# A change to a kernel

A Trainium2 kernel in raw Bass. Each change is traced through the code before it is run; then its result is given, and at the end why.

## The inputs

From the reference program:

~~~python
kernel_name = 'mk_flamingo_gated_d1_seqx_r2_9a1a53'
~~~

The reference program's inputs, by name, type and shape:

~~~text
x: float32 [8, 512, 512]
ctx_1024: float32 [8, 512, 512]
g_xattn: float32 [1]
g_ffn: float32 [1]
L0_xattn_w_sim: float32 [1536]
L0_xattn_b_sim: float32 [1]
L0_xattn_W_qv: float32 [2048, 512]
L0_xattn_b_qv: float32 [512]
L0_ffn_Wq: float32 [512, 512]
L0_ffn_Wk: float32 [512, 512]
L0_ffn_Ws: float32 [512, 40]
L0_ffn_Wd: float32 [512, 40]
L0_ffn_Wv: float32 [5, 512, 64]
L0_ffn_Wo: float32 [5, 64, 512]
~~~

## The kernel

This version passes the check below. Parts that the changes do not touch are left out, as marked.

~~~python
from contextlib import ExitStack
import concourse.bass as bass
from concourse import mybir
F32 = mybir.dt.float32
F32R = mybir.dt.float32r
I32 = mybir.dt.int32
BF16 = mybir.dt.bfloat16
ALU = mybir.AluOpType
ACT = mybir.ActivationFunctionType
AX_X = mybir.AxisListType.X
P = 128
EPS = 1e-5
# ... lines 13 to 46 left out
def cross_attention(nc, x, ctx, ctx_t, g_xattn, w_sim, w_sim_cols, b_sim, w_qv, b_qv, x1, x1_norm):
    B, T, D = x.shape
    NT, ND = T // P, D // P
    assert NT == ND == 4
    with ExitStack() as mem:
# ... lines 52 to 504 left out
        def _(pe):
# ... lines 506 to 551 left out
                    pe.wait_ge(b_dve, b * 6 + 3)
                    pe.matmul(ps_b[:, 0:1], ones[0:1, :], gmax[:], start=True, stop=True).then_inc(b_pe, 1)
                elif step == 2:
                    pe.wait_ge(bexp_ready, b + 1)
                    pe.matmul(ps_b[:, 0:1], ones[:], bsum[:], start=True, stop=True).then_inc(b_pe, 1)
                else:
                    pe.wait_ge(b_dve, b * 6 + 6)
                    for t in range(NT):
                        last = pe.matmul(ps_b[:, t * P:(t + 1) * P], batt[:, t:t + 1].broadcast_to([P, P]), ident[:],
                                         start=True, stop=True)
                    last.then_inc(b_pe, 1)
            def feats(b, t, part):
                out = ps_f[:, t % 2, :]
                cols = slice(t * P, (t + 1) * P)
                if part == 0:
                    if t >= 2:
                        pe.wait_ge(x1_ready, b * NT + t - 1)
                    pe.wait_ge(ht_lo, b * ND + ND)
                    pe.wait_ge(w_lo, ND)
                    product(out, lambda l, k: h_t2[:, l, k, cols], lambda r, k: wh[:, r, k, :], True, False)
                elif part == 1:
                    pe.wait_ge(eh_lo, b * ND + ND)
                    pe.wait_ge(w_lo, 2 * ND)
                    product(out, lambda l, k: eh_t2[:, l, k, cols], lambda r, k: weh[:, r, k, :], False, False)
                else:
                    pe.wait_ge(wec_lo, b * ND + ND)
                    pe.wait_ge(et_lo, b * ND + ND)
                    product(out, lambda l, k: e_t2[:, l, k, cols], lambda r, k: wec[:, r, k, :], False,
                            True).then_inc(feat_ps, 1)
            LAST_FEATS = [(2, 2), (3, 0), (3, 1), (3, 2)]
            def first_feats(b, more):
                for k in range(ND):
                    attend(b, k)
                    row_weights(b, k)
                for n, (t, part) in enumerate([(0, 0), (1, 0), (0, 1), (1, 1), (0, 2), (1, 2)]):
                    feats(b, t, part)
                    if more and n >= 2:
                        turn_e(b + 1, n - 2)
                for part in range(2):
                    feats(b, 2, part)
            def softmax(b, first):
                scores(b, 0)
                for t in range(NT):
                    if not first:
                        feats(b - 1, *LAST_FEATS[t])
                    elif t + 1 < NT:
                        scores(b, t + 1)
                    turn_a(b, t)
                    if not first and t + 1 < NT:
                        scores(b, t + 1)
            for t in range(NT):
                turn_e(0, t)
            softmax(0, True)
            with pe.Fori(0, B - 1) as b:
                first_feats(b, True)
                softmax(b + 1, False)
            first_feats(B - 1, False)
            for t, part in LAST_FEATS:
                feats(B - 1, t, part)
def expert_attention(nc, x1, x1_norm, g_ffn, wq, wk, w_vsd, wo, out):
    B, T, D = x1.shape
    NT, ND = T // P, D // P
    H, DH = 8, 64
    NV = wo.shape[0]
    E = NV // DH
    NL = H * E
    NX = NV + 2 * NL
    PAIRS = H // 2
    KZ = -(-NV // P)
    SCALE = float(DH) ** -0.5
    assert NT == ND == 4 and 2 * DH == P and w_vsd.shape[1] == NX and wq.shape[1] == D and H * DH == D
    SHARED = KZ * P - NV
    def tile_at(k):
        return min(k * P, NV - P)
    STEPS = H * NT
    LAG = 2
    SPLIT_LAG = LAG + 1
    PV_AT = [NT + LAG + 1, NT + LAG + 2, NT + LAG + 3, NT + LAG + 3]
    SUM_AT = PV_AT[-1] + 1
    TURN_O_AT = SUM_AT + NT + 3
# ... lines 632 to 653 stand in the diff
        for what in PLAN.get(n, []) + PLAN.get(n - STEPS, []):
            if what[2] == 0:
                ORDER.append(what[:2])
    assert len(ORDER) % RING == 0 and all(n < CUT for what in ORDER[-RING:] for n in PLAN if what + (0,) in PLAN[n])
    def bank_of(what):
        return ORDER.index(what) % RING
    def ended(n):
        return [what[:2] for what in PLAN.get(n, []) if what[0] not in "qk" or what[2] == PARTS - 1]
    with ExitStack() as mem:
        def sb(name, shape, dt=F32):
            return mem.enter_context(nc.sbuf_tensor(name, shape, dt))
        def sem(name):
            return mem.enter_context(nc.semaphore(name + "_2"))
        ident = sb("ident_2", [P, P])
        gate = sb("gate_2", [P, 1])
        gate_raw = sb("gate_raw_2", [P, 1])
        wq2 = sb("wq2", [P, 2, ND, D], F32R)
        wk2 = sb("wk2", [P, 2, ND, D], F32R)
        wx2 = sb("wx2", [P, 2, ND, NX], F32R)
        wo2 = sb("wo2", [P, 2, KZ, D], F32R)
        stage = sb("stage_2", [P, NT, D])
        y_t2 = sb("y_t2", [P, 2, ND, T], F32R)
        q_nat = sb("q_nat", [P, 2, T], F32R)
        q_st = sb("q_st", [P, 2, 2, 2, T], F32R)
        k_st = sb("k_st", [P, 2, 2, T], F32R)
        xv = sb("xv", [P, NT, E, DH])
        logits = sb("logits", [P, 2, NT * H, E])
        beaten = sb("beaten", [P, 2 * NT * H, E, E], BF16)
        rank = logits[:].rearrange("p s g e -> p (s g) e")
        pick = sb("pick", [P, 2, NT, H, E])
        sig = sb("sig", [P, NT * H, E])
        coef = sb("coef", [P, H, NT, E])
        v_acc = sb("v_acc", [P, 2, NT, 2, DH])
        v_tmp = sb("v_tmp", [P, NT, 2, DH])
        v_st = sb("v_st", [P, 4, NT, 2, DH], F32R)
        probs = sb("probs", [P, 2, T])
        pt2 = sb("pt2", [P, 2, 2, NT, T], F32R)
        o_tmp = sb("o_tmp", [P, T])
        o_t = sb("o_t", [P, T])
        attn = sb("attn", [P, NT, 2, DH])
        z = sb("z", [P, NT, NV])
        z_tmp = sb("z_tmp", [P, NT, E, DH])
        z_t2 = sb("z_t2", [P, 2, KZ, T], F32R)
        x_res = sb("x_res", [P, NT, D])
        norm = sb("norm", [P, 2, NT])
        nmax = sb("nmax_2", [P, STEPS])
        den = sb("den_2", [P, H, NT])
        rden = sb("rden_2", [P, H, NT])
        ps_s = mem.enter_context(nc.psum_tensor("ps_s_2", [P, 2, T], F32))
        ps_p = mem.enter_context(nc.psum_tensor("ps_p_2", [P, 2, NT, P], F32))
        ps_o = mem.enter_context(nc.psum_tensor("ps_o_2", [P, T], F32))
        ps_r = mem.enter_context(nc.psum_tensor("ps_r_2", [P, RING, D], F32))
        gate_loaded = sem("gate_loaded")
        cleared = sem("cleared")
        ident_ready = sem("ident_ready")
        gate_ready = sem("gate_ready")
        x1_loaded = sem("x1_loaded")
        xres_loaded = sem("xres_loaded")
        out_stored = sem("out_stored")
        w_loaded = {name: [sem(f"{name}_loaded{k}") for k in range(KZ if name == "wo" else ND)]
                    for name in ("wq", "wk", "wx", "wo")}
        w_hi = {name: sem(name + "_hi") for name in ("wq", "wk", "wx", "wo")}
        w_lo = {name: sem(name + "_lo") for name in ("wq", "wk", "wx", "wo")}
        norm_ready = sem("norm_ready")
        y_dve = sem("y_dve")
        y_act = sem("y_act")
        yt_ps = sem("yt_ps")
        yt_hi = sem("yt_hi")
        yt_lo = sem("yt_lo")
        ex_ps = sem("ex_ps")
        xv_ready = sem("xv_ready")
        logits_ready = sem("logits_ready")
        compared = sem("compared")
        gates = sem("gates")
        sig_exp = sem("sig_exp")
        pick_ready = sem("pick_ready")
        mask_ready = sem("mask_ready")
        q_ps = sem("q_ps")
        q_hi = sem("q_hi")
        q_lo = sem("q_lo")
# ... lines 734 to 781 left out
        COMPARISONS = 2 * (E - 1)
        V_STEPS = 2 * E - 1
# ... lines 784 to 787 left out
        def mix_product(eng, done, tiles, b, h):
            p, a = h // 2, h % 2
            zv = z[:, tiles, :].rearrange("p t (e k) -> p t e k", e=E)
            if a == 0:
                eng.wait_ge(attn_ready, b * PAIRS + p + 1)
            eng.wait_ge(coef_ready, b * PAIRS + p + 1)
            if h:
                eng.wait_ge(done, b * Z_STEPS + 2 * h - 1)
            shape = [P, tiles.stop - tiles.start, E, DH]
            eng.tensor_tensor(z_tmp[:, tiles] if h else zv, attn[:, tiles, a, :].unsqueeze(2).broadcast_to(shape),
                              coef[:, h, tiles, :].unsqueeze(3).broadcast_to(shape), ALU.mult).then_inc(done, 1)
        def mix_sum(eng, done, tiles, b, h):
            if h:
                zv = z[:, tiles, :].rearrange("p t (e k) -> p t e k", e=E)
# ... lines 802 to 807 left out
        def _(sp):
# ... lines 809 to 812 left out
            def spread_q(b, p):
                sp.wait_ge(q_lo, b * PAIRS + p + 1)
# ... lines 815 to 835 left out
            for n, (name, k) in enumerate(WEIGHT_TILES):
# ... lines 837 to 856 left out
        def _(pool):
# ... lines 858 to 866 left out
            def mix_values(b, p, first=False):
                count = (b * PAIRS + p) * V_STEPS
# ... lines 869 to 871 left out
                if p >= 2 or not first:
                    pool.wait_ge(v_lo, b * PAIRS + p - 1)
                acc = v_acc[:, p % 2]
                shape = [P, NT, 2, DH]
                for e in range(E):
# ... lines 877 to 899 left out
            for p in range(PAIRS):
                mix_pair(B - 1, p)
        @block.scalar
        def _(act):
# ... lines 904 to 914 left out
            def scores_exp(b, n, first):
                act.wait_ge(nmax_ready, b * STEPS + n + 1)
                if n >= 2 or not first:
                    act.wait_ge(pt_ps, b * STEPS + n - 1)
                act.activation(probs[:, n % 2, :], ps_s[:, n % 2, :], ACT.Exp, bias=nmax[:, n:n + 1],
                               accum_out=den[:, n // NT, n % NT:n % NT + 1]).then_inc(p_exp, 1)
            def probs_hi(b, n, first):
                h, t = n // NT, n % NT
                act.wait_ge(pt_ps, b * STEPS + n + 1)
                if t == 0 and (h >= 2 or not first):
                    act.wait_ge(o_ps, b * H + h - 1)
                act.activation(pt2[:, h % 2, 0, :, t * P:(t + 1) * P], ps_p[:, n % 2], ACT.Copy).then_inc(pt_hi, 1)
            def value_hi(b, p, first):
                act.wait_ge(v_steps, (b * PAIRS + p + 1) * V_STEPS)
                if p >= 2 or not first:
                    act.wait_ge(o_ps, b * H + 2 * p - 2)
                act.activation(pair_values(p, 0), v_acc[:, p % 2], ACT.Copy).then_inc(v_hi, 1)
            def out_half(b, h, first):
                act.wait_ge(o_ps, b * H + h + 1)
                if h or not first:
                    act.wait_ge(o_ready, b * H + h)
                act.activation(o_tmp[DH:P, :], ps_o[0:DH, :], ACT.Copy).then_inc(o_half, 1)
            def part_hi(b, name, n, first):
                ps = ps_r[:, bank_of((name, n)), :]
                if name == "turn_y":
                    act.wait_ge(yt_ps, b * NT + n + 1)
                    if n == 0 and not first:
                        act.wait_ge(k_ps, b * PAIRS)
                    act.activation(y_t2[:, 0, :, n * P:(n + 1) * P], ps.rearrange("p (k t) -> p k t", k=ND),
                                   ACT.Copy).then_inc(yt_hi, 1)
                elif name == "experts":
                    act.wait_ge(ex_ps, b * NT + n + 1)
                    if n == 0 and not first:
                        act.wait_ge(v_steps, b * PAIRS * V_STEPS)
                        act.wait_ge(mask_ready, b)
                    act.activation(logits[:, :, n * H:(n + 1) * H, :],
                                   ps[:, NV:NX].rearrange("p (s h e) -> p s h e", s=2, h=H),
                                   ACT.Copy).then_inc(logits_ready, 1)
                    act.activation(xv[:, n], ps[:, 0:NV].rearrange("p (e k) -> p e k", e=E),
                                   ACT.Copy).then_inc(xv_ready, 1)
                elif name == "q":
                    act.wait_ge(q_ps, b * PAIRS + n + 1)
                    if n:
                        act.wait_ge(q_spread[(n - 1) % 2], b * (PAIRS * 32) + ((n - 1) // 2 + 1) * 64)
                    elif not first:
                        act.wait_ge(q_spread[1], b * (PAIRS * 32))
                    act.activation(q_nat[:, 0, :], ps, ACT.Copy, scale=SCALE).then_inc(q_hi, 1)
                elif name == "k":
                    act.wait_ge(k_ps, b * PAIRS + n + 1)
                    for a in range(2):
                        own = head_rows(a)
                        act.activation(k_st[own, n % 2, a, :], ps[own, :], ACT.Copy).then_inc(k_hi, 1)
                elif name == "turn_o":
                    act.wait_ge(to_ps, b * PAIRS + n + 1)
                    if n:
                        act.wait_ge(z_dve, b * Z_STEPS + 4 * n - 1)
                        act.wait_ge(z_pool, b * Z_STEPS + 4 * n - 1)
                    act.activation(attn[:], ps.rearrange("p (t a k) -> p t a k", t=NT, a=2),
                                   ACT.Copy).then_inc(attn_ready, 1)
                elif name == "turn_z":
                    act.wait_ge(zt_ps, b * KZ + n + 1)
                    act.activation(z_t2[:, 0, n, :], ps, ACT.Copy).then_inc(zt_hi, 1)
            def step(b, n, first=False):
                for h in range(H):
                    if n == NT * h + SUM_AT:
                        out_half(b, h, first)
                if 0 <= n - SPLIT_LAG < STEPS:
                    probs_hi(b, n - SPLIT_LAG, first)
                if 0 <= n < STEPS:
                    scores_exp(b, n, first)
                for name, i in ended(n - 1):
                    if name != "turn_z":
                        part_hi(b, name, i, first)
                if n == TURN_Z_AT:
                    for k in range(KZ):
                        part_hi(b, "turn_z", k, first)
                if n in VALUE_AT:
                    value_hi(b, VALUE_AT.index(n), first)
                if n == NORMALISE_AT:
                    normalise(b)
# ... lines 995 to 1007 stand in the diff
            def take_norm(b):
                if not (isinstance(b, int) and b == 0):
                    dve.wait_ge(y_act, b * 2)
                dve.tensor_scalar(norm[:], x1_norm[:, :, bass.ds(b * NT, NT)], 1.0, None, ALU.mult).then_inc(norm_ready, 1)
            def normalise(b):
                dve.wait_ge(norm_ready, b + 1)
                dve.wait_ge(x1_loaded, b * 16 + 16)
                for t in (0, 1):
                    dve.tensor_scalar(stage[:, t, :], stage[:, t, :], norm[:, 0, t:t + 1], norm[:, 1, t:t + 1], ALU.mult,
                                      ALU.add).then_inc(y_dve, 1)
            def row_max(b, n):
                dve.wait_ge(s_ready, b * STEPS + n + 1)
                dve.tensor_reduce(nmax[:, n:n + 1], ps_s[:, n % 2, :], AX_X, ALU.max, negate=True).then_inc(nmax_ready, 1)
            def probs_lo(b, n):
                h, t = n // NT, n % NT
                dve.wait_ge(pt_hi, b * STEPS + n + 1)
                dve.tensor_tensor(pt2[:, h % 2, 1, :, t * P:(t + 1) * P], ps_p[:, n % 2],
                                  pt2[:, h % 2, 0, :, t * P:(t + 1) * P].bitcast(F32), ALU.subtract).then_inc(pt_lo, 1)
            def value_lo(b, p):
                dve.wait_ge(v_hi, b * PAIRS + p + 1)
                dve.tensor_tensor(pair_values(p, 1), v_acc[:, p % 2], pair_values(p, 0).bitcast(F32),
                                  ALU.subtract).then_inc(v_lo, 1)
            def out_sum(b, h, first):
                p, a = h // 2, h % 2
                dve.wait_ge(o_half, b * H + h + 1)
                if a == 0 and (p or not first):
                    dve.wait_ge(to_ps, b * PAIRS + p)
                dve.tensor_tensor(o_t[head_rows(a), :], ps_o[DH:P, :], o_tmp[DH:P, :], ALU.add).then_inc(o_ready, 1)
            def row_sums(b, p):
                dve.wait_ge(p_exp, b * STEPS + PAIR * p + PAIR)
                heads = slice(2 * p, 2 * p + 2)
                dve.reciprocal(rden[:, heads, :], den[:, heads, :]).then_inc(rden_ready, 1)
            def coefficients(b, p):
                heads = slice(2 * p, 2 * p + 2)
                dve.wait_ge(rden_ready, b * PAIRS + p + 1)
                if p == 0:
                    dve.wait_ge(mask_ready, b + 1)
                dve.tensor_tensor(coef[:, heads], pick[:, 1, :, heads, :].rearrange("p t h e -> p h t e"),
                                  rden[:, heads, :].unsqueeze(3).broadcast_to([P, 2, NT, E]),
                                  ALU.mult).then_inc(coef_ready, 1)
            def part_lo(b, name, n):
                ps = ps_r[:, bank_of((name, n)), :]
                if name == "turn_y":
                    cols = slice(n * P, (n + 1) * P)
                    dve.wait_ge(yt_hi, b * NT + n + 1)
                    dve.tensor_tensor(y_t2[:, 1, :, cols], ps.rearrange("p (k t) -> p k t", k=ND),
                                      y_t2[:, 0, :, cols].bitcast(F32), ALU.subtract).then_inc(yt_lo, 1)
                elif name == "q":
                    dve.wait_ge(q_hi, b * PAIRS + n + 1)
                    dve.scalar_tensor_tensor(q_nat[:, 1, :], ps, SCALE, q_nat[:, 0, :].bitcast(F32), ALU.mult,
                                             ALU.subtract).then_inc(q_lo, 1)
                elif name == "k":
                    for a in range(2):
                        own, other = head_rows(a), head_rows(1 - a)
                        dve.wait_ge(k_hi, b * H + 2 * n + a + 1)
                        dve.tensor_tensor(k_st[other, n % 2, a, :], ps[own, :], k_st[own, n % 2, a, :].bitcast(F32),
                                          ALU.subtract).then_inc(k_lo, 1)
                elif name == "turn_z":
                    dve.wait_ge(zt_hi, b * KZ + n + 1)
                    dve.tensor_tensor(z_t2[:, 1, n, :], ps, z_t2[:, 0, n, :].bitcast(F32),
                                      ALU.subtract).then_inc(zt_lo, 1)
                elif name == "result":
                    if n == 0:
                        dve.wait_ge(xres_loaded, b * 16 + 16)
                        dve.wait_ge(gate_ready, 1)
                    dve.wait_ge(res_ps, b * NT + n + 1)
                    dve.scalar_tensor_tensor(x_res[:, n, :], ps, gate[:, 0:1], x_res[:, n, :],
                                             ALU.mult, ALU.add).then_inc(out_ready, 1)
            def compare(b, experts):
                dve.wait_ge(logits_ready, b * NT + NT)
                flat = logits[:].rearrange("p s g e -> p (s g) e")
                groups = 2 * NT * H
                for k in experts:
                    for others, before in ((slice(k + 1, E), ALU.is_gt), (slice(0, k), ALU.is_ge)):
                        if others.stop > others.start:
                            dve.tensor_tensor(beaten[:, :, k, others], flat[:, :, others],
                                              flat[:, :, k:k + 1].broadcast_to([P, groups, others.stop - others.start]),
                                              before).then_inc(compared, 1)
            def count_better(b):
                dve.wait_ge(sig_exp, b + 1)
                dve.tensor_scalar(sig[:], sig[:], 1.0, None, ALU.add).then_inc(gates, 1)
                dve.wait_ge(compared, (b + 1) * COMPARISONS)
                dve.tensor_reduce(rank, beaten[:], AX_X, ALU.add).then_inc(gates, 1)
            def route_values(b, first):
                dve.wait_ge(gates, b * 3 + 1)
                dve.reciprocal(sig[:], sig[:]).then_inc(gates, 1)
                if not first:
                    dve.wait_ge(v_steps, b * PAIRS * V_STEPS)
                dve.wait_ge(gates, b * 3 + 3)
                dve.scalar_tensor_tensor(pick[:, 0].rearrange("p t h e -> p (t h) e"), rank[:, 0:NT * H], 1.5, sig[:],
                                         ALU.is_lt, ALU.mult).then_inc(pick_ready, 1)
            def route_out(b, first):
                if not first:
                    dve.wait_ge(coef_ready, b * PAIRS)
                dve.tensor_scalar(pick[:, 1].rearrange("p t h e -> p (t h) e"), rank[:, NT * H:], 1.5, None,
                                  ALU.is_lt).then_inc(mask_ready, 1)
            def step(b, n, first=False):
                if 0 <= n < STEPS:
                    row_max(b, n)
                spread(b, n, 0)
                if n == NORMALISE_AT:
                    take_norm(b)
                if 0 <= n - SPLIT_LAG < STEPS:
                    probs_lo(b, n - SPLIT_LAG)
                for h in range(H):
# ... lines 1113 to 1121 stand in the diff
                if n - 1 in VALUE_AT:
                    value_lo(b, VALUE_AT.index(n - 1))
# ... lines 1124 to 1132 stand in the diff
                if n == 0:
                    route_values(b, first)
                    route_out(b, first)
                if n == NORMALISE_AT:
                    normalise(b)
                spread(b, n, 2)
            def spread(b, n, place):
                for p in range(PAIRS):
                    at = PAIR * p + TURN_O_AT
                    if (n, place) == (PAIR * p + PAIR, 0):
                        row_sums(b, p)
                    if (n, place) == (PAIR * p + PAIR, 2):
                        coefficients(b, p)
                    for (step_at, place_at), mix, h in zip(MIX_LAST if p == PAIRS - 1 else MIX_PLACES,
                                                           (mix_product, mix_sum) * 2, (0, 0, 1, 1)):
                        if (n, place) == (at + step_at, place_at):
                            mix(dve, z_dve, slice(0, vector_tiles(p)), b, 2 * p + h)
# ... lines 1150 to 1166 stand in the diff
            pe.wait_ge(ident_ready, 1)
            def wait_read(b, what):
                name, n = what
                if name == "turn_y":
                    pe.wait_ge(yt_lo, b * NT + n + 1)
                elif name == "experts":
                    pe.wait_ge(logits_ready, b * NT + n + 1)
                    pe.wait_ge(xv_ready, b * NT + n + 1)
                elif name == "q":
                    pe.wait_ge(q_lo, b * PAIRS + n + 1)
                elif name == "k":
                    pe.wait_ge(k_lo, b * H + 2 * n + 2)
                elif name == "turn_o":
                    pe.wait_ge(attn_ready, b * PAIRS + n + 1)
                elif name == "turn_z":
                    pe.wait_ge(zt_lo, b * KZ + n + 1)
                else:
                    pe.wait_ge(out_ready, b * NT + n + 1)
            AHEAD = {what[:2] for n in PLAN if n < CUT for what in PLAN[n]}
            def wait_bank(b, what, first, last):
                place = ORDER.index(what) - RING
                while True:
                    before = ORDER[place]
                    offset = (before in AHEAD) - (what in AHEAD) - (place < 0)
                    if not (first and offset < 0) and not (last and offset > 0):
                        wait_read(b + offset, before)
                        return
                    place -= RING
                    if first and place < 0:
                        return
            def shared_part(b, name, n, part, first, last):
                ps = ps_r[:, bank_of((name, n)), :]
                if part == 0:
                    wait_bank(b, (name, n), first, last)
                if name == "turn_y":
                    pe.wait_ge(*((y_dve, b * 2 + n + 1) if n < 2 else (y_act, b * 2 + n - 1)))
                    for k in range(ND):
                        end = pe.transpose(ps[:, k * P:(k + 1) * P], stage[:, n, k * P:(k + 1) * P], ident[:])
                    end.then_inc(yt_ps, 1)
                elif name in "qk":
                    if part == 0:
                        pe.wait_ge(yt_lo, b * NT + NT)
                        if first:
                            pe.wait_ge(w_lo["w" + name], ND)
                    w2 = wq2 if name == "q" else wk2
                    every = [(k, l, r) for k in range(ND) for l, r in PASSES]
                    size = len(every) // PARTS
                    for m in range(part * size, part * size + size):
                        k, l, r = every[m]
                        end = pe.matmul(ps, w2[:, l, k, n * P:(n + 1) * P], y_t2[:, r, k, :], start=m == 0,
                                        stop=m == len(every) - 1)
                    if part == PARTS - 1:
                        end.then_inc(q_ps if name == "q" else k_ps, 1)
                elif name == "experts":
                    pe.wait_ge(yt_lo, b * NT + n + 1)
                    if first:
                        pe.wait_ge(w_lo["wx"], ND)
                    every = [(k, l, r) for k in range(ND) for l, r in PASSES]
                    for m, (k, l, r) in enumerate(every):
                        end = pe.matmul(ps[:, 0:NX], y_t2[:, l, k, n * P:(n + 1) * P], wx2[:, r, k, :], start=m == 0,
                                        stop=m == len(every) - 1)
                    end.then_inc(ex_ps, 1)
                elif name == "turn_o":
                    pe.wait_ge(o_ready, b * H + 2 * n + 2)
                    for t in range(NT):
                        end = pe.transpose(ps[:, t * P:(t + 1) * P], o_t[:, t * P:(t + 1) * P], ident[:])
                    end.then_inc(to_ps, 1)
                elif name == "turn_z":
                    if n == 0:
                        pe.wait_ge(z_dve, (b + 1) * Z_STEPS)
                        pe.wait_ge(z_pool, (b + 1) * Z_STEPS)
                    for t in range(NT):
                        end = pe.transpose(ps[:, t * P:(t + 1) * P], z[:, t, tile_at(n):tile_at(n) + P], ident[:])
                    end.then_inc(zt_ps, 1)
                else:
                    if n == 0:
                        pe.wait_ge(zt_lo, b * KZ + KZ)
                        pe.wait_ge(w_lo["wo"], KZ)
                    every = [(k, l, r) for k in range(KZ) for l, r in PASSES]
                    for m, (k, l, r) in enumerate(every):
# ... lines 1247 to 1249 left out
            def scores(b, n, first):
                h, t = n // NT, n % NT
                slot, a = h // 2 % 2, h % 2
                if n % PAIR == 0:
                    pe.wait_ge(q_spread[slot], b * (PAIRS * 32) + (h // 4 + 1) * 64)
                    pe.wait_ge(k_lo, b * H + h + 2)
                if n >= 2 or not first:
                    pe.wait_ge(p_exp, b * STEPS + n - 1)
# ... lines 1258 to 1261 left out
            def turn_probs(b, n, first):
                pe.wait_ge(p_exp, b * STEPS + n + 1)
                if n >= 2 or not first:
                    pe.wait_ge(pt_lo, b * STEPS + n - 1)
# ... lines 1266 to 1268 left out
            def values(b, h, k, first):
                if k == 0:
                    pe.wait_ge(pt_lo, b * STEPS + NT * h + NT)
                    pe.wait_ge(v_lo, b * PAIRS + h // 2 + 1)
# ... lines 1273 to 1279 left out
            def step(b, n, first=False, last=False):
                if 0 <= n < STEPS:
                    scores(b, n, first)
                if 0 <= n - LAG < STEPS:
# ... lines 1284 to 1288 left out
                for name, i, part in PLAN.get(n, []):
                    shared_part(b, name, i, part, first, last)
            for n in range(CUT - STEPS, CUT):
                step(0, n, first=True)
            with pe.Fori(0, B - 1) as b:
                for n in range(CUT, CUT + STEPS):
                    step(b, n)
                    step(b + 1, n - STEPS)
            for n in range(CUT, CUT + STEPS):
# ... lines 1298 to 1339 left out
~~~

## The check

Each version is built for the chip and then run in the instruction-level simulator with its race detector on. The run must end, and the outputs must be finite and agree with the reference within bounds. A version can fail by a data race, a semaphore race, a deadlock, NaN or inf, wrong values, a read of memory that it has not written, or a refusal by the build. The simulator fills memory that was never written with NaN and refuses most reads of bytes that still belong to an earlier tile.

## Change 1, to the kernel above

~~~diff
--- before.py
+++ after.py
@@ -632,22 +632,26 @@
     PAIR = 2 * NT
     PARTS = 2
     VALUE_AT = [5, 12, 18, 23]
-    GATES_AT = -5
     TURN_Z_AT = TURN_O_AT + PAIR * (PAIRS - 1) + 4
     PLAN = {-11: [("turn_y", 0, 0), ("turn_y", 1, 0)], -10: [("turn_y", 2, 0), ("turn_y", 3, 0)]}
-    for p, (q_at, k_at) in enumerate([(-5, -3), (2, 4), (7, 9), (17, 19)]):
+    Q_AT = [(-6, -6), (2, 2), (6, 7), (18, 18)]
+    K_AT = [(-2, -2), (3, 4), (8, 10), (19, 20)]
+    EXPERTS_AT = [-9, -8, -5, -4]
+    for p in range(PAIRS):
+        PLAN.setdefault(TURN_O_AT + PAIR * p, []).append(("turn_o", p, 0))
         for part in range(PARTS):
-            PLAN.setdefault(q_at + part, []).append(("q", p, part))
-            PLAN.setdefault(k_at + part, []).append(("k", p, part))
-        PLAN.setdefault(TURN_O_AT + PAIR * p, []).insert(0, ("turn_o", p, 0))
+            PLAN.setdefault(Q_AT[p][part], []).append(("q", p, part))
+            PLAN.setdefault(K_AT[p][part], []).append(("k", p, part))
     for t in range(NT):
-        PLAN.setdefault(-9 + t, []).append(("experts", t, 0))
-    for t, n in enumerate([1, 2, 2, 3]):
-        PLAN.setdefault(TURN_Z_AT + n, []).append(("result", t, 0))
+        PLAN.setdefault(EXPERTS_AT[t], []).append(("experts", t, 0))
+        PLAN.setdefault(TURN_Z_AT + 1 + t, []).append(("result", t, 0))
     PLAN[TURN_Z_AT] = [("turn_z", k, 0) for k in range(KZ)]
-    NORMALISE_AT = min(PLAN)
+    NORMALISE_AT = min(PLAN) - 2
+    GATES_AT = EXPERTS_AT[-1] + 1
     CUT = 21
-    assert min(PLAN) >= CUT - STEPS and max(PLAN) < CUT + STEPS
+    EARLY = CUT - 2
+    assert CUT - STEPS <= min(PLAN) and EARLY - STEPS <= NORMALISE_AT
+    assert max(PLAN) < CUT + STEPS and max(PLAN) + 1 < EARLY + STEPS
     RING = 3
     ORDER = []
     for n in range(CUT, CUT + STEPS):
@@ -995,13 +999,13 @@
                 if n == GATES_AT:
                     act.wait_ge(logits_ready, b * NT + NT)
                     act.activation(sig[:], logits[:, 0], ACT.Exp, scale=-1.0).then_inc(sig_exp, 1)
-            for n in range(CUT - STEPS, CUT):
+            for n in range(EARLY - STEPS, EARLY):
                 step(0, n, True)
             with act.Fori(0, B - 1) as b:
-                for n in range(CUT, CUT + STEPS):
+                for n in range(EARLY, EARLY + STEPS):
                     step(b, n)
                     step(b + 1, n - STEPS)
-            for n in range(CUT, CUT + STEPS):
+            for n in range(EARLY, EARLY + STEPS):
                 step(B - 1, n)
         @block.vector
         def _(dve):
@@ -1113,9 +1117,9 @@
                     if n == NT * h + SUM_AT:
                         out_sum(b, h, first)
                 spread(b, n, 1)
-                for name, i in ended(n - 2):
-                    if name == "q":
-                        part_lo(b, name, i)
+                for p in range(PAIRS):
+                    if ("q", p) in ended(n - 1 if p == 0 else n - 2):
+                        part_lo(b, "q", p)
                 if n == TURN_Z_AT:
                     for k in range(KZ):
                         part_lo(b, "turn_z", k)
@@ -1124,9 +1128,9 @@
                 for name, i in ended(n - 1):
                     if name in ("turn_y", "k", "result"):
                         part_lo(b, name, i)
+                if n == GATES_AT:
+                    compare(b, range(0, E // 2))
                 if n == GATES_AT + 1:
-                    compare(b, range(0, E // 2))
-                if n == GATES_AT + 2:
                     compare(b, range(E // 2, E))
                 if n == -1:
                     count_better(b)
@@ -1150,17 +1154,17 @@
             MIX_PLACES = [(2, 0), (2, 2), (3, 1), (4, 0)]
             MIX_LAST = [(1, 2), (2, 0), (2, 2), (3, 0)]
             dve.wait_ge(cleared, 3)
-            for n in range(CUT - STEPS, CUT):
+            for n in range(EARLY - STEPS, EARLY):
                 step(0, n, True)
                 if n == NORMALISE_AT:
                     for name, k in WEIGHT_TILES:
                         if name in ("wx", "wo"):
                             take_weight_lo(dve, name, k)
             with dve.Fori(0, B - 1) as b:
-                for n in range(CUT, CUT + STEPS):
+                for n in range(EARLY, EARLY + STEPS):
                     step(b, n)
                     step(b + 1, n - STEPS)
-            for n in range(CUT, CUT + STEPS):
+            for n in range(EARLY, EARLY + STEPS):
                 step(B - 1, n)
         @block.tensor
         def _(pe):
~~~

### Trace

**Step 1, the hunks in order.**
- Plan hunk: moves q, k, experts and result positions, moves GATES_AT from -5 to -3 and NORMALISE_AT from -11 to -13, adds EARLY = 19, and changes ORDER, hence the banks of `ps_r` (RING = 3).
- ACT loops: run -13..18, then 19..50 paired with b+1. PE stays at CUT = 21.
- DVE q low part: pair 0 one step after its product, the others still two.
- DVE compare: halves at -3 and -2.
- DVE loops: as ACT.

No buffer, shape or semaphore is added.

**Step 2, constants.** STEPS = 32, SUM_AT = 10, TURN_O_AT = 17, TURN_Z_AT = 45. PLAN spans -11..49. The asserts read -11 <= -11, -13 <= -13, 49 < 53 and 50 < 51; all hold. ORDER has 24 + KZ entries, so the ring assert needs KZ divisible by 3. NV is 5 * 64 = 320, so KZ = 3 and the length is 27.

**Step 3, ORDER.** With n = 21..52 and PLAN[n] before PLAN[n-32]: 0-3 turn_y 0..3, 4 ex0, 5 ex1, 6 to1, 7 q0, 8 ex2, 9 ex3, 10 k0, 11 to2, 12 q1, 13 k1, 14 q2, 15 k2, 16 to3, 17-19 turn_z, 20-23 results, 24 to0, 25 q3, 26 k3. The last three lie below CUT, so the second assert holds. The build does not stop here.

**Step 4, can a bank wait close a cycle?** Batch b+1 step m runs beside batch b step m+32. Each tile's predecessor is three places back.
- ty0 at -11 needs to0 of the old batch, read by ACT at 18. ty1 needs q3, DVE 20. ty2 at 22 needs k3, DVE 21.
- ty3 at -10 needs ty0's low part, in DVE step -10. ACT and DVE step (b,22) need only PE scores(22), turn_probs and older values, all ahead of ty3 on PE.
- ex0 at -9 needs ty1 (-10). ex1 at -8 needs ty2 (-9). to1 at 25 needs new ty3 (-9 = 23).
- q0 at -6 needs ex0 (ACT -8). ex2 at -5 needs ex1 (-7). ex3 at -4 needs old to1 (ACT 26 = -6).
- k0 at -2 needs q0 (DVE -5). to2 at 33 needs new ex2 (ACT -4). q1 at 2 needs ex3 (ACT -3). k1 at 3 needs k0 (-1).
- q2 at 6 needs old to2 (ACT 34 = 2). k2 at 8 needs q1 (DVE 4). to3 at 41 needs new k1 (DVE 5 = 37).
- turn_z at 45 needs q2 (DVE 9 = 41), k2 (DVE 11 = 43) and to3 (ACT 42).
- Results at 46, 47, 48 need turn_z (45). r3 at 49 needs r0 (DVE 47).
- to0 at 17 = 49 needs r1 (DVE 48). q3 at 50 needs r2 (DVE 49). k3 at 51 needs r3 (DVE 50).

Every producer is reachable before its consumer.

**Step 5, first and last batches.** First: ex3 skips to1 and falls to ty3. q2 falls to ex2, to0 to k2, q3 to k1, k3 to q2; each is in the same bank. Last: to1 falls to to0, to2 to k3, to3 to q3, turn_z 0 to to2, turn_z 1 to to1. `place -= RING` keeps the bank.

**Step 6, split k2.** Part 0 is at 8, part 1 at 10, with to3 between. k2 has index 15, bank 0; to3 has index 16, bank 1. Per the Trainium skill's PSUM page, `first_mm` clears bits only in the bank it writes, so the open group survives. Part 0 starts at m == 0, and the increment sits on part 1.

**Step 7, is k_st overwritten too early?** k2 uses slot 0, last read by pair 0 scores at n <= 7. ACT writes after `k_ps`, incremented by a PE product at 10. The tensor engine page says matmuls complete in program order, so those reads are over. k1 (PE 4) follows the old pair 3 scores (31 = -1), k3 (PE 20) follows pair 1 scores (15), and k0 (PE 30) follows pair 2 (23). Scores 0, 8, 16, 24 wait on k_lo made at -1, 5, 11, 21.

**Step 8, the earlier q0 low part.** q0's second part ends at -6. ACT at -5 writes q_nat after `q_spread[1]` reaches b*128. DVE at -5 waits `q_hi`, b*PAIRS + 1, before reading the bank and q_nat[:, 0]. The overwrite of q_nat[:, 1] inherits the spread wait through q_hi. No hole.

**Step 9, routing.** ex3 ends at -4, so ACT copies it at -3 before its own `wait_ge(logits_ready, b * NT + NT)`. DVE compare at -3 waits for the same value, and ACT needs nothing that DVE issues after it. `count_better` at -1 waits for sig_exp and for COMPARISONS before rank overwrites logits, so the exp read is finished. beaten is rewritten after DVE's own `wait_ge(gates, b * 3 + 3)` in `route_values`, which counts the reduce that read it. sig is rewritten after ex0's wait on v_steps, which follows pick_ready.

**Step 10, steps 19 and 20 lose first=True on ACT and DVE.** At those steps no out_half or out_sum falls (they fall at 4h+10), probs_hi handles n = 16 and 17 (h = 4), and scores_exp has n >= 2. q3 waits as `n` nonzero. No branch changes. The tail ends at 50, where result 3 of step 49 is taken by `ended(n - 1)`.

**Step 11, normalisation two steps earlier.** take_norm waits `y_act, b * 2` before overwriting norm. PE turn_y waits y_dve and y_act. In the prologue it is still the first step, so the weight parts keep their place. Question: does DVE at (b+1,-13), beside b's step 19, block something the load needs? It waits `x1_loaded, b * 16 + 16` before q3's low part, which falls at step 20. Formerly that part came at 20 and the wait at 21. If the SP queue placed spread_q(b, 3), which waits `q_lo`, ahead of the next x1 load, DVE and SP would lock. The SP order is in left-out lines and cannot be settled. The stage is free once turn_y is done, around -10, so an early load is possible; the printed lines show no cycle.

**Step 12, mixes beside step 19.** DVE at (19, 0) waits for attn_ready 1, made by ACT at 18 from to0 at PE 17. ACT's normalise then waits on norm_ready, which DVE issues in its step 19 without needing later ACT work. It closes.

**Step 13, weighing.** Banks, slots and routing all close. The riskiest new access in printed code is q0's low part at -5, closed by `dve.wait_ge(q_hi, b * PAIRS + n + 1)`. The remaining exposure is a deadlock through the unseen SP order of step 11, possible but not shown. The forecast is a pass.

Verdict before the run: it passes the check (chance of passing: 77 in 100).

### Result

The version passed the check.

## Why change 1 passed

A near version deadlocked:

~~~text
DeadlockException: Deadlock detected!
simulate(): machine quiescent with 53 timeline(s) still parked — deadlock:
  core 0 I-2006: parked on SemWait { wait: SyncWait { sync_type: semaphore, id: 185, ant_name: Some("wx_lo_2"), wait_mode: sem_ge_imm, wait_value: Some(4), wait_reg: None }, receive_overhead_ns: 0 }
  core 0 I-2183: parked on SemWait { wait: SyncWait { sync_type: semaphore, id: 199, ant_name: Some("pick_ready_2"), wait_mode: sem_ge_imm, wait_value: Some(1), wait_reg: None }, receive_overhead_ns: 8 }
[cut]
~~~

From that version to this one:

~~~diff
--- before.py
+++ after.py
@@ -650,5 +650,7 @@
     GATES_AT = EXPERTS_AT[-1] + 1
     CUT = 21
-    assert min(PLAN) >= CUT - STEPS and max(PLAN) < CUT + STEPS
+    EARLY = CUT - 2
+    assert CUT - STEPS <= min(PLAN) and EARLY - STEPS <= NORMALISE_AT
+    assert max(PLAN) < CUT + STEPS and max(PLAN) + 1 < EARLY + STEPS
     RING = 3
     ORDER = []
@@ -998,11 +1000,11 @@
                     act.wait_ge(logits_ready, b * NT + NT)
                     act.activation(sig[:], logits[:, 0], ACT.Exp, scale=-1.0).then_inc(sig_exp, 1)
-            for n in range(CUT - STEPS, CUT):
+            for n in range(EARLY - STEPS, EARLY):
                 step(0, n, True)
             with act.Fori(0, B - 1) as b:
-                for n in range(CUT, CUT + STEPS):
+                for n in range(EARLY, EARLY + STEPS):
                     step(b, n)
                     step(b + 1, n - STEPS)
-            for n in range(CUT, CUT + STEPS):
+            for n in range(EARLY, EARLY + STEPS):
                 step(B - 1, n)
         @block.vector
@@ -1153,5 +1155,5 @@
             MIX_LAST = [(1, 2), (2, 0), (2, 2), (3, 0)]
             dve.wait_ge(cleared, 3)
-            for n in range(CUT - STEPS, CUT):
+            for n in range(EARLY - STEPS, EARLY):
                 step(0, n, True)
                 if n == NORMALISE_AT:
@@ -1160,8 +1162,8 @@
                             take_weight_lo(dve, name, k)
             with dve.Fori(0, B - 1) as b:
-                for n in range(CUT, CUT + STEPS):
+                for n in range(EARLY, EARLY + STEPS):
                     step(b, n)
                     step(b + 1, n - STEPS)
-            for n in range(CUT, CUT + STEPS):
+            for n in range(EARLY, EARLY + STEPS):
                 step(B - 1, n)
         @block.tensor
~~~

The place most easily broken is `NORMALISE_AT = min(PLAN) - 2`. min(PLAN) is -11, so normalising falls at step -13. ACT and DVE run it only in a step whose n equals that value, so their loops must reach it. `range(EARLY - STEPS, EARLY)` is -13 to 18, and `assert ... EARLY - STEPS <= NORMALISE_AT` holds as -13 <= -13. In the loop, step(b, 19) is paired with step(b + 1, -13), so every batch gets it.

The near version has the same NORMALISE_AT, but ACT and DVE run from `CUT - STEPS` = -11, and its assert tests only min(PLAN) and max(PLAN), not NORMALISE_AT. No step has n == -13. `take_norm`, `normalise` and the `take_weight_lo` calls for wx and wo under `if n == NORMALISE_AT` are never issued. That is the message: a wait for `wx_lo_2` to reach 4, which is ND, never ends. The parked waiter is probably in left-out lines and not PE's `pe.wait_ge(w_lo["wx"], ND)`, because PE issues in order and stops earlier, at turn_y's wait on y_dve, which is never incremented either. `pick_ready_2` at 1 is likely the far end of the same chain (its waiter is left out): no experts, so no logits, so no routing.

The rule comes from the code: work triggered by equality with a step number exists only if that number lies in the engine's range. The message confirms it. The earlier positions also need the bank order to stay free of a cycle, which `wait_bank` and the plan keep.

On a chip. No chip run of this version is shown, and a pass in the simulator leaves that open.

The trace in hindsight. The forecast was right. Step 2 decided it with "-13 <= -13", and step 11 added "In the prologue it is still the first step"; neither said that a start at -11 would drop normalising and the wx and wo low parts altogether. ORDER, the bank predecessors, the first and last fallbacks and the k_st slots recount as written. Step 11 rested partly on the left-out SP order, a possible lock between `x1_loaded` and `q_lo`; the pass settles that doubt for the simulated run only.

To carry over. When a schedule moves work that is triggered by `n == CONSTANT`, check that the constant lies inside the step range of every engine that tests it (for one below `EARLY`, in the prologue and as the paired next-batch step), and that the asserts cover that constant and not only min(PLAN).
